# A change to a kernel

A Trainium2 kernel in raw Bass. Each change is traced through the code before it is run; then its result is given, and at the end why.

## The inputs

From the reference program:

~~~python
kernel_name = 'mk_perceiver_d1_seqx_r4_88d1f6'
~~~

The reference program's inputs, by name, type and shape:

~~~text
x: float32 [64, 64, 256]
ctx_1024: float32 [64, 256, 256]
L0_xattn_Wq: float32 [256, 1024]
L0_xattn_Wkv: float32 [256, 2048]
L0_xattn_Wo: float32 [1024, 256]
L0_xattn_bo: float32 [256]
L0_attn_Wq: float32 [256, 256]
L0_attn_Wk: float32 [256, 256]
L0_attn_Wv: float32 [256, 256]
L0_attn_ln_gamma: float32 [256]
L0_attn_ln_beta: float32 [256]
L0_ffn_w1: float32 [1024, 256]
L0_ffn_conv_w: float32 [1024, 1, 3]
L0_ffn_conv_b: float32 [1024]
L0_ffn_w2: float32 [256, 1024]
~~~

## The kernel

This version passes the check below. Parts that the changes do not touch are left out, as marked.

~~~python
from contextlib import ExitStack
import concourse.bass as bass
from concourse import mybir
ALU = mybir.AluOpType
ACT = mybir.ActivationFunctionType
AX = mybir.AxisListType
F32 = mybir.dt.float32
F16 = mybir.dt.float16
BF16 = mybir.dt.bfloat16
P = 128
B, S, NK, D = 64, 64, 256, 256
KD = D // P
HX, EX = 16, 64
INNER = HX * EX
H2, E2 = 16, 16
HID = 1024
NM = HID // P
GB = 4
NG = B // GB
GT = GB * S
QH = HX // 4
STEPS = 16
EPS = 1e-5
MAGIC = 12582912.0
NBANK = 8
BANKED = ("S", "T", "PV", "qp", "q", "lnT", "out", "y", "A2", "Aq", "Ak", "Av", "AS", "AT", "APV",
          "F2", "F3", "F4", "F5", "F6", "WS")
PAIRED = ("T", "PV", "qp", "q", "lnT", "out", "A2", "Aq", "Ak", "Av", "AT", "F2")
EXTRA = [
    ([("qp", 1, 1)], [], [("CX", 3)]),
# ... lines 31 to 35 left out
    ([("qp", 2, 3)], [("Aq",)], [("F3", 2), ("Ak",), ("F3b", 1), ("MK", 0)]),
    ([("qp", 3, 0)], [("out", 0), ("X1a",)], [("F3", 3), ("F3b", 2), ("Av",)]),
    ([("lnT",)], [("qp", 3, 1), ("AS", 0, 0)], [("AS", 0, 1), ("F3b", 3)]),
    ([("q", 4)], [("F4", 0, 0)], [("F4", 0, 1), ("qp", 3, 2), ("AX", 0), ("MK", 1)]),
# ... lines 40 to 42 left out
    ([("q", 5)], [("AT", 1, 0)], [("AT", 1, 1), ("qp", 4, 2), ("CX", 0)]),
    ([("qp", 4, 3)], [("out", 2)], [("CX", 1), ("APV", 1), ("F6",), ("A7",)]),
    ([("qp", 5, 0)], [("A7a",)], [("CX", 2), ("A7b",)]),
]
WEIGHTS = {1: [("W", 0)], 4: [("W", 1)], 8: [("W", 2)], 10: [("W", 3), ("WS", 3)], 13: [("W", 4), ("WS", 4)]}
PROLOGUE = [("X1",), ("X1a",), ("lnT",), ("WQ",), ("q", 0), ("WK",), ("q", 1), ("C0", 0), ("qp", 0, 0), ("qp", 0, 1),
            ("qp", 0, 2), ("qp", 0, 3), ("C0", 1), ("S", 0), ("EX", 0), ("qp", 1, 0), ("RC", 0), ("C0", 2), ("C0", 3)]
def present(e, i):
    cross, nxt, prev, ffn = i < NG, i < NG - 1, 1 <= i <= NG, i >= 2
    k = e[0]
    if k in ("S", "EX", "RC"):
        return cross and (e[1] < STEPS or nxt)
    if k == "T":
        return cross
    if k == "PV":
        return cross if e[1] else prev
    if k in ("qp", "q"):
        return cross and (e[1] < 4 or nxt)
    if k in ("lnT", "X1", "X1a"):
        return nxt
    if k == "CX":
        return nxt if e[1] < 3 else cross and prev
    if k == "out":
        return prev if e[1] == 3 else cross
    if k in ("y", "RB", "XB", "MK") or k[0] == "A":
        return prev
    return ffn
def events(i):
    out = []
    for s in range(STEPS):
        first, second, third = EXTRA[s]
        step = [("S", s + 1)] + first + [("T", s), ("EX", s + 1)] + second + [("RC", s + 1), ("PV", s)] + third
        out += [e for e in step if present(e, i)]
        if i == 0:
            out += WEIGHTS.get(s, [])
    return out
LISTS = {i: events(i) for i in (0, 1, 2, NG - 1, NG, NG + 1)}
FIRST_LOOP, END_LOOP = 2, NG - 1
FULL = [e for e in LISTS[2] if e[0] in BANKED]
_sevens = (-len(FULL)) % NBANK
BANK_OF = {}
# ... lines 84 to 88 left out
PRO_BANK = {}
for _n, _e in enumerate([e for e in PROLOGUE if e[0] in BANKED]):
    PRO_BANK[_e] = _n % NBANK
def freed_by_act(e):
    return e[0] in ("S", "F4", "F5")
def n_full(e):
    return int(e[0] in BANKED)
def n_pair(e):
    return int(e[0] in PAIRED)
def n_moved_d(e):
    return int(e[0] in BANKED and not freed_by_act(e))
def n_moved_a(e):
    return {"EX": 1, "F4b": 2, "F5": 1}.get(e[0], 0)
class Iteration:
    def __init__(self, key, i):
        self.key, self.i = key, i
        self.events = PROLOGUE if key < 0 else LISTS[key]
    def before(self, f, k=0):
# ... lines 107 to 125 left out
    def thru(self, f, e):
        n = self.events.index(e)
        return self.before(f, sum(f(x) for x in self.events[:n + 1]))
    def bank(self, e):
        return PRO_BANK[e] if self.key < 0 else BANK_OF[e]
    def before_key(self):
        order = [-1, 0, 1, 2, NG - 1, NG, NG + 1]
        return 2 if self.key in (2,) else order[order.index(self.key) - 1]
    def before_lists(self):
        return [LISTS[1], LISTS[2]] if self.key == 2 else [PROLOGUE if self.before_key() < 0 else LISTS[self.before_key()]]
    def thru_last(self, f, e):
        return self.before(f, -min(sum(f(y) for y in l[l.index(e) + 1:]) for l in self.before_lists()))
def release_event(e):
    return {"S": ("EX",) + e[1:], "F4": ("F4b",) + e[1:2]}.get(e[0], e)
def bank_free(it, e):
    def last_user(l, banks):
        return next((x for x in reversed(l) if x[0] in BANKED and banks[x] == it.bank(e)), None)
# ... lines 143 to 158 left out
    (f, after), = found.items()
    return f, it.before(f, -min(after))
def program(nc, x, ctx_n, ctx_t, wq, wkT, wv, wo, bo, w2q, w2k, w2v, gamma, beta, w1T, w2T, cw, cb, dist, out):
    with ExitStack() as st:
        def sb(name, shape, dt):
            return st.enter_context(nc.sbuf_tensor(name, shape, dt))
        def sem(name):
            return st.enter_context(nc.semaphore(name))
# ... lines 167 to 175 left out
        ident, identb = sb("ident", [P, P], F32), sb("identb", [P, P], BF16)
        ones = sb("ones", [P, P], F32)
        mask = sb("mask", [P, 8], F16)
        neghalf, magic = sb("neghalf", [P, 2], F32), sb("magic", [P, 1], F32)
# ... lines 180 to 182 left out
        xin, xn = sb("xin", [P, 2, D], F32), sb("xn", [P, 2, D], F32)
# ... lines 184 to 186 left out
        E = sb("E", [P, 2, 2, NK], F32)
# ... lines 188 to 191 left out
        x1 = sb("x1", [P, 2, D], F32)
        an = sb("an", [P, 2, D], F32)
        aT_hi, aT_lo = sb("aT_hi", [P, KD, GT], F16), sb("aT_lo", [P, KD, GT], F16)
        q2_hi, q2_lo = sb("q2_hi", [P, KD, GT], F16), sb("q2_lo", [P, KD, GT], F16)
        k2_hi, k2_lo = sb("k2_hi", [P, KD, GT], F16), sb("k2_lo", [P, KD, GT], F16)
        kd_hi, kd_lo = sb("kd_hi", [P, KD, 2, 8, S], F16), sb("kd_lo", [P, KD, 2, 8, S], F16)
        vd_hi, vd_lo = sb("vd_hi", [P, GB, 8, 2, E2], F16), sb("vd_lo", [P, GB, 8, 2, E2], F16)
        W = sb("W", [P, H2, S], F32)
        nm2, ds2, rd2 = sb("nm2", [P, 2, H2], F32), sb("ds2", [P, 2, H2], F32), sb("rd2", [P, 2, H2], F32)
        p2_hi, p2_lo = sb("p2_hi", [P, 8, P], F16), sb("p2_lo", [P, 8, P], F16)
        on = sb("on", [P, 2, D], F32)
        x2, yo = sb("x2", [P, 2, D], F32), sb("yo", [P, 2, D], F32)
        xh = sb("xh", [P, 2, D], F32)
# ... lines 205 to 207 left out
        nf, nb = sb("nf", [P, HID], F32), sb("nb", [P, HID], BF16)
# ... lines 209 to 212 left out
        stat = {c: dict(bn=sb(f"bn{c}", [P, 2, 6], F32), tmp=sb(f"tmp{c}", [P, 5, 2], F32), nmean=sb(f"nm{c}", [P, 2], F32),
                        veps=sb(f"ve{c}", [P, 2], F32), rstd=sb(f"rs{c}", [P, 2], F32), nmr=sb(f"nr{c}", [P, 2], F32))
                for c in "XAOF"}
        stg = sT[:].rearrange("p a b -> p (a b)")
        wk_st = [o_hi[:].rearrange("p a b c -> p (a b c)").bitcast(F32), o_lo[:].rearrange("p a b c -> p (a b c)").bitcast(F32)]
        ps = [st.enter_context(nc.psum_tensor(f"bank{i}", [P, 512], F32)) for i in range(NBANK)]
        full = sem("bank_full")
        hi_ready = sem("hi_ready")
        moved_d = sem("bank_moved_by_vector")
        moved_a = sem("bank_moved_by_scalar")
        moved = {n_moved_d: moved_d, n_moved_a: moved_a}
        consts, small_in, wq_in, wk_in, wk_split, stage_in, w_hi, w_split, w_steps, w_done = (sem(n) for n in (
            "consts", "small_in", "wq_in", "wk_in", "wk_split", "stage_in", "w_hi", "w_split", "w_steps", "w_done"))
        c_in = [sem("ctx_in0"), sem("ctx_in1")]
        chi, clo = sem("ctx_hi"), sem("ctx_lo")
        x_in, xn_done, xres_in, xres_b = sem("x_in"), sem("xn_done"), sem("xres_in"), sem("xres_biased")
        max_done, exp_done, rden_done, scaled = sem("max_done"), sem("exp_done"), sem("rden_done"), sem("scaled")
        st_ready = {c: sem(f"var_ready{c}") for c in "XAOF"}
        rs_half = {c: sem(f"rstd_ready{c}") for c in "XAOF"}
        rs_ready = {c: sem(f"norm_ready{c}") for c in "XAOF"}
        steps_of = {c: sem(f"steps{c}") for c in "XAOF"}
        an_done, x1_beta = sem("an_done"), sem("x1_beta")
        kdh, kdl = sem("kd_hi_ready"), sem("kd_lo_ready")
        a_max, a_sub, a_exp, a_sum, a_rd = sem("a_max"), sem("a_sub"), sem("a_exp"), sem("a_sum"), sem("a_rd")
        on_n, on_g, x2_done = sem("on_normed"), sem("on_gamma"), sem("x2_done")
# ... lines 238 to 240 left out
        out_in = sem("out_in")
        block = st.enter_context(nc.Block())
        rows2 = lambda t: t.rearrange("(t p) d -> p t d", p=P)
        two = lambda t: t.rearrange("p (k t) -> p k t", k=2)
        def iterations(eng, body):
            body(Iteration(0, 0))
            body(Iteration(1, 1))
            with eng.Fori(FIRST_LOOP, END_LOOP) as i:
                body(Iteration(2, i))
            for k in (NG - 1, NG, NG + 1):
                body(Iteration(k, k))
        @block.sync
        def _(sp):
            sp.dma_start(xin[:], rows2(x[0:GT, :])).then_inc(x_in, 16)
            sp.dma_start(stg[:], wq.rearrange("(k p) e -> p k e", p=P)).then_inc(wq_in, 16)
            for r in range(2):
                for half in range(2):
                    sp.dma_start(wk_st[r][64 * half:64 * half + 64, :],
                                 wkT[r * 512:(r + 1) * 512, :].rearrange("(h e) d -> e h d", e=EX)).then_inc(wk_in, 16)
            def load_ctx(n, buf):
                sp.dma_start(cst[:, buf, 0], ctx_n[n].rearrange("(k p) d -> p k d", p=P)).then_inc(c_in[buf], 16)
                sp.dma_start(cst[:, buf, 1], ctx_t[n].rearrange("(k p) d -> p k d", p=P)).then_inc(c_in[buf], 16)
            load_ctx(0, 0)
            load_ctx(1, 1)
            sp.dma_start(x1[:], rows2(x[0:GT, :])).then_inc(xres_in, 16)
            for n in (2, 3):
                sp.wait_ge(clo, n - 1)
                load_ctx(n, n % 2)
            for dst, src in ((bo_b, bo), (gam, gamma), (bet, beta)):
                sp.dma_start(dst[:], src.rearrange("(a d) -> a d", a=1).broadcast_to([P, D])).then_inc(small_in, 16)
            for dst, src in ((dw, dist), (cws, cw), (cbs, cb)):
                sp.dma_start(dst[:], src).then_inc(small_in, 16)
            def next_ctx(i, b):
                sp.wait_ge(clo, 4 * i + (3 + b))
                load_ctx(4 * i + (4 + b), b % 2)
            def body(it):
                i = it.i
                if present(("X1",), it.key):
                    sp.wait_ge(xn_done, i + 1)
                    sp.dma_start(xin[:], rows2(x[bass.ds((i + 1) * GT, GT), :])).then_inc(x_in, 16)
                if present(("CX", 0), it.key):
                    next_ctx(i, 0)
                    next_ctx(i, 1)
                if it.key == 0:
                    for j, w in enumerate((wv, wo, None, w1T, w2T)):
                        sp.wait_ge(w_split, j + 1)
                        if w is None:
                            for m, ww in enumerate((w2q, w2k, w2v)):
                                sp.dma_start(stg[:, m * 512:(m + 1) * 512], ww.rearrange("(k p) e -> p k e", p=P)).then_inc(stage_in, 16)
                        else:
                            sp.dma_start(stg[:], w.rearrange("(k p) e -> p k e", p=P)).then_inc(stage_in, 16)
                if present(("CX", 0), it.key):
                    next_ctx(i, 2)
                if present(("F6",), it.key):
                    sp.wait_ge(moved_d, it.thru(n_moved_d, ("F6",)))
                    sp.dma_start(rows2(out[bass.ds((i - 2) * GT, GT), :]), yo[:]).then_inc(out_in, 16)
                if present(("CX", 0), it.key):
                    next_ctx(i, 3)
                if present(("A7",), it.key) and it.key < NG:
                    sp.wait_ge(x2_done, i)
                    sp.dma_start(x1[:], rows2(x[bass.ds(i * GT, GT), :])).then_inc(xres_in, 16)
            iterations(sp, body)
            sp.wait_ge(out_in, 16 * NG)
        @block.gpsimd
        def _(pool):
            for t, v in ((ident, 0.0), (identb, 0.0), (ones, 1.0), (neghalf, -0.5), (magic, MAGIC), (vd_hi, 0.0), (vd_lo, 0.0),
                         (mask, 1.0)):
                pool.memset(t[:], v).then_inc(consts, 1)
            pool.wait_ge(consts, 8)
            for m in (ident, identb):
                pool.affine_select(out=m[:], in_=m[:], compare_op=ALU.not_equal, fill=1.0, base=0,
                                   pattern=[[-1, P]], channel_multiplier=1).then_inc(consts, 1)
            pool.affine_select(out=mask[:], in_=mask[:], compare_op=ALU.is_ge, fill=0.0, base=0,
                               pattern=[[-E2, 8]], channel_multiplier=1).then_inc(consts, 1)
            pool.wait_ge(consts, 11)
            pool.affine_select(out=mask[:], in_=mask[:], compare_op=ALU.is_ge, fill=0.0, base=E2 - 1,
                               pattern=[[E2, 8]], channel_multiplier=-1).then_inc(consts, 1)
            def inverse_root(c, n):
                z = stat[c]
                pool.wait_ge(st_ready[c], n + 1)
                pool.tensor_tensor(z["rstd"][:], z["veps"][:], neghalf[:], ALU.pow).then_inc(rs_half[c], 1)
                pool.wait_ge(rs_half[c], n + 1)
                pool.tensor_tensor(z["nmr"][:], z["nmean"][:], z["rstd"][:], ALU.mult).then_inc(rs_ready[c], 1)
            def split_low(n, b):
                pool.wait_ge(chi, n + 1)
                pool.tensor_tensor(c_lo[:, b], cst[:, b % 2], c_hi[:, b], ALU.subtract).then_inc(clo, 1)
            def scale(idx, slot):
                pool.wait_ge(rden_done, idx + 1)
                pool.tensor_tensor(E[:, slot], E[:, slot], rden[:, slot, :].unsqueeze(2).broadcast_to([P, 2, NK]),
                                   ALU.mult).then_inc(scaled, 1)
            def body(it):
                i = it.i
                for e in it.events:
                    k = e[0]
                    if k == "C0":
                        split_low(e[1], e[1])
                    elif k == "RC":
                        scale(16 * i + e[1], e[1] % 2)
                    elif k == "CX":
                        split_low(4 * i + (4 + e[1] if e[1] < 3 else 3), e[1])
                    elif k == "X1":
                        inverse_root("X", i + 1 if it.key >= 0 else 0)
                    elif k == "A1":
                        inverse_root("A", i - 1)
                    elif k == "A7":
                        inverse_root("O", i - 1)
                    elif k == "F1":
                        inverse_root("F", i - 2)
                    elif k == "RB":
                        pool.wait_ge(xres_in, 16 * i)
                        pool.tensor_tensor(x1[:], x1[:], bo_b[:].unsqueeze(1).broadcast_to([P, 2, D]), ALU.add).then_inc(xres_b, 1)
                    elif k == "XB":
                        pool.wait_ge(an_done, i)
                        pool.tensor_tensor(x1[:], x1[:], bet[:].unsqueeze(1).broadcast_to([P, 2, D]), ALU.add).then_inc(x1_beta, 1)
                    elif k == "MK":
                        t = e[1]
                        if t == 0:
                            pool.wait_ge(moved_d, it.thru(n_moved_d, ("Ak",)))
                        else:
                            pool.wait_ge(full, it.thru(n_full, ("AS", 0, 1)))
                        for m in range(KD):
                            last = pool.tensor_tensor(kd_lo[:, m], k2_lo[:, m, t * P:(t + 1) * P].rearrange("p (b k) -> p b k", b=2).unsqueeze(2).broadcast_to([P, 2, 8, S]),
                                                      mask[:].unsqueeze(1).unsqueeze(3).broadcast_to([P, 2, 8, S]), ALU.mult)
                        last.then_inc(kdl, 1)
                    elif k == "AS" and e[2] == 1:
                        pool.wait_ge(a_max, 2 * i + (e[1] - 1))
                        pool.tensor_tensor(W[:], W[:], nm2[:, e[1]].unsqueeze(2).broadcast_to([P, H2, S]), ALU.add).then_inc(a_sub, 1)
                    elif k == "A7b":
                        pool.wait_ge(on_n, i)
                        pool.tensor_tensor(on[:], on[:], gam[:].unsqueeze(1).broadcast_to([P, 2, D]), ALU.mult).then_inc(on_g, 1)
                        pool.wait_ge(on_g, i)
                        pool.tensor_tensor(x2[:], on[:], x1[:], ALU.add).then_inc(x2_done, 1)
# ... lines 373 to 376 left out
        def _(act):
            def normalise(c, n, dst, src, done):
                act.wait_ge(rs_ready[c], n + 1)
                z = stat[c]
                for t in range(2):
                    last = act.activation(dst[:, t, :], src[:, t, :], ACT.Identity, scale=z["rstd"][:, t:t + 1], bias=z["nmr"][:, t:t + 1])
                last.then_inc(done, 1)
            def split_high(b, cnt):
                act.wait_ge(c_in[b % 2], cnt)
                act.activation(c_hi[:, b], cst[:, b % 2], ACT.Copy).then_inc(chi, 1)
            def body(it):
                i = it.i
                for e in it.events:
# ... lines 390 to 428 left out
                    elif k == "Av":
                        for pr in range(2):
                            r = slice(64 * pr, 64 * pr + 64)
                            last = act.activation(vd_hi[r, :, :, pr, :], bank[r, :].rearrange("p (b h e) -> p b h e", b=GB, h=8), ACT.Copy)
                        last.then_inc(hi_ready, 1)
                    elif k == "AT":
                        act.activation(p2_hi[:, 4 * e[2]:4 * e[2] + 4, :], bank[:].rearrange("p (h t) -> p h t", h=4), ACT.Copy).then_inc(hi_ready, 1)
                    elif k == "F2":
                        act.activation(xqT_hi[:], two(bank[:]), ACT.Copy).then_inc(hi_ready, 1)
# ... lines 438 to 497 left out
        def _(dve):
            def statistics(c, src, n):
                z, step, b = stat[c], steps_of[c], 8 * n
                for t in range(2):
                    dve.bn_stats(z["bn"][:, t, :], src[:, t, :]).then_inc(step, 1)
                tmp, bn = z["tmp"], z["bn"]
                dve.wait_ge(step, b + 2)
                dve.tensor_tensor(tmp[:, 0, :], bn[:, :, 1], bn[:, :, 4], ALU.add).then_inc(step, 1)
                dve.tensor_tensor(tmp[:, 1, :], bn[:, :, 1], bn[:, :, 4], ALU.subtract).then_inc(step, 1)
                dve.tensor_tensor(tmp[:, 2, :], bn[:, :, 2], bn[:, :, 5], ALU.add).then_inc(step, 1)
                dve.wait_ge(step, b + 5)
                dve.tensor_scalar(z["nmean"][:], tmp[:, 0, :], -0.5, None, ALU.mult).then_inc(step, 1)
                dve.scalar_tensor_tensor(tmp[:, 3, :], tmp[:, 1, :], 0.25, tmp[:, 1, :], ALU.mult, ALU.mult).then_inc(step, 1)
                dve.tensor_scalar(tmp[:, 4, :], tmp[:, 2, :], 1.0 / D, EPS, ALU.mult, ALU.add).then_inc(step, 1)
                dve.wait_ge(step, b + 8)
                dve.tensor_tensor(z["veps"][:], tmp[:, 3, :], tmp[:, 4, :], ALU.add).then_inc(st_ready[c], 1)
            def split_weight(dst, src, hi, n):
                dve.wait_ge(w_hi, n)
                return dve.tensor_tensor(dst, src, hi, ALU.subtract)
            def body(it):
                i = it.i
                for e in it.events:
# ... lines 520 to 522 left out
                    def low(dst, src, hi):
                        dve.wait_ge(hi_ready, it.thru(n_pair, e))
                        return dve.tensor_tensor(dst, src, hi, ALU.subtract)
# ... lines 526 to 565 left out
                    elif k == "X1":
                        n = i + 1 if it.key >= 0 else 0
                        dve.wait_ge(x_in, 16 * n + 16)
                        statistics("X", xin, n)
                    elif k == "A1":
                        dve.wait_ge(moved_d, it.thru(n_moved_d, ("y", 1)))
                        statistics("A", x1, i - 1)
                    elif k == "A7":
                        dve.wait_ge(moved_d, it.thru(n_moved_d, ("APV", 1)))
                        statistics("O", on, i - 1)
                    elif k == "F1":
                        dve.wait_ge(x2_done, i - 1)
                        statistics("F", x2, i - 2)
                    elif k == "A2":
                        low(aT_lo[:], two(bank[:]), aT_hi[:]).then_inc(moved_d, 1)
                    elif k == "Aq":
                        low(q2_lo[:], two(bank[:]), q2_hi[:]).then_inc(moved_d, 1)
                    elif k == "Ak":
                        if it.key > 1:
                            dve.wait_ge(kdl, 2 * i - 2)
                        low(k2_lo[:], two(bank[:]), k2_hi[:]).then_inc(moved_d, 1)
                    elif k == "MK":
                        t = e[1]
                        for m in range(KD):
                            last = dve.tensor_tensor(kd_hi[:, m], k2_hi[:, m, t * P:(t + 1) * P].rearrange("p (b k) -> p b k", b=2).unsqueeze(2).broadcast_to([P, 2, 8, S]),
                                                     mask[:].unsqueeze(1).unsqueeze(3).broadcast_to([P, 2, 8, S]), ALU.mult)
                        last.then_inc(kdh, 1)
                    elif k == "Av":
                        for pr in range(2):
                            r = slice(64 * pr, 64 * pr + 64)
                            last = low(vd_lo[r, :, :, pr, :], bank[r, :].rearrange("p (b h e) -> p b h e", b=GB, h=8), vd_hi[r, :, :, pr, :])
                        last.then_inc(moved_d, 1)
                    elif k == "AS":
                        t, m = e[1:]
# ... lines 600 to 602 left out
                        if m == 1:
                            dve.wait_ge(moved_d, it.thru(n_moved_d, e))
                            dve.tensor_reduce(nm2[:, t, :], W[:], AX.X, ALU.max, negate=True).then_inc(a_max, 1)
                    elif k == "AT":
                        t, c = e[1:]
                        if c == 0:
                            dve.wait_ge(a_exp, 2 * i + (t - 1))
                            dve.tensor_reduce(ds2[:, t, :], W[:], AX.X, ALU.add).then_inc(a_sum, 1)
                        low(p2_lo[:, 4 * c:4 * c + 4, :], bank[:].rearrange("p (h t) -> p h t", h=4), p2_hi[:, 4 * c:4 * c + 4, :]).then_inc(moved_d, 1)
                        if c == 1:
                            dve.wait_ge(a_sum, 2 * i + (t - 1))
                            dve.reciprocal(rd2[:, t, :], ds2[:, t, :]).then_inc(a_rd, 1)
                    elif k == "APV":
                        t = e[1]
                        dve.wait_ge(full, it.thru(n_full, e))
                        dve.wait_ge(a_rd, 2 * i + (t - 1))
                        dve.tensor_tensor(on[:, t, :].rearrange("p (h e) -> p h e", h=H2), bank[:, 0:D].rearrange("p (h e) -> p h e", h=H2),
                                          rd2[:, t, :].unsqueeze(2).broadcast_to([P, H2, E2]), ALU.mult).then_inc(moved_d, 1)
                    elif k == "F1b":
                        b = 5 * i - 10
# ... lines 623 to 720 left out
        def _(pe):
            def mm3(o, pairs):
                n, k = 3 * len(pairs), 0
                for ah, al, bh, bl in pairs:
                    for a, b in ((ah, bh), (ah, bl), (al, bh)):
                        last = pe.matmul(o, a, b, start=(k == 0), stop=(k == n - 1))
                        k += 1
                return last
            def body(it):
                i = it.i
                def whole(e):
                    pe.wait_ge(moved_d, it.thru(n_moved_d, e))
                for e in it.events:
# ... lines 734 to 845 left out
                    elif k == "AS":
                        t, m = e[1:]
                        if m == 0:
                            whole(("Aq",))
                            pe.wait_ge(kdh, 2 * i + (t - 1))
                            pe.wait_ge(kdl, 2 * i + (t - 1))
                        for j, (qa, ka) in enumerate(((q2_hi, kd_hi), (q2_hi, kd_lo), (q2_lo, kd_hi))):
                            for b2 in range(2):
                                b = 2 * t + b2
                                last = pe.matmul(bank[64 * b2:64 * b2 + 64, :], qa[:, m, b * S:(b + 1) * S],
                                                 ka[:, m, b2].rearrange("p h k -> p (h k)"), start=(j == 0), stop=(j == 2))
# ... lines 857 to 863 left out
                    elif k == "APV":
                        t = e[1]
                        whole(("AT", t, 1))
                        for h in range(8):
                            for j, (pa, va) in enumerate(((p2_hi, vd_hi), (p2_hi, vd_lo), (p2_lo, vd_hi))):
                                for b2 in range(2):
                                    last = pe.matmul(bank[64 * b2:64 * b2 + 64, 32 * h:32 * h + 32], pa[:, h, b2 * S:(b2 + 1) * S],
# ... lines 871 to 898 left out
                    elif k == "WS":
                        j = e[1] - 3
                        pe.wait_ge(w_steps, 6 * j + 1)
                        last = pe.matmul(bank[:, 0:1], ones[:], wsum[:, j:j + 1], start=True, stop=True)
                    last.then_inc(full, 1)
            pe.wait_ge(consts, 12)
            body(Iteration(-1, 0))
            iterations(pe, body)
def kernel(x, ctx_1024, L0_xattn_Wq, L0_xattn_Wkv, L0_xattn_Wo, L0_xattn_bo, L0_attn_Wq, L0_attn_Wk, L0_attn_Wv,
           L0_attn_ln_gamma, L0_attn_ln_beta, L0_ffn_w1, L0_ffn_conv_w, L0_ffn_conv_b, L0_ffn_w2):
    import numpy as _np
    import concourse.bacc as _bacc
    from concourse import mybir as _mybir
    from concourse.bass_utils import run_bass_kernel_spmd as _run
    nc = _bacc.Bacc("TRN2", target_bir_lowering=False, num_devices=1)
    a = lambda v: _np.ascontiguousarray(_np.asarray(v))
    c, kv = a(ctx_1024), a(L0_xattn_Wkv)
    pos = _np.arange(S)
    dist = (_np.abs(pos[None, :] - pos[:, None]) / float(S) * D ** -0.5).astype(_np.float32)
    arrays = {
        "x": a(x).reshape(B * S, D), "ctx_n": c, "ctx_t": a(c.transpose(0, 2, 1)),
        "wq": a(L0_xattn_Wq), "wkT": a(kv[:, :INNER].T), "wv": a(kv[:, INNER:]), "wo": a(L0_xattn_Wo), "bo": a(L0_xattn_bo),
        "w2q": a(a(L0_attn_Wq).T), "w2k": a(a(L0_attn_Wk).T),
        "w2v": a(a(L0_attn_Wv).reshape(H2 // 2, 2, E2, D).transpose(3, 1, 0, 2).reshape(D, D)),
        "gamma": a(L0_attn_ln_gamma), "beta": a(L0_attn_ln_beta),
        "w1T": a(a(L0_ffn_w1).T), "w2T": a(a(L0_ffn_w2).T),
        "cw": a(a(L0_ffn_conv_w)[:, 0].reshape(NM, P, 3).transpose(1, 0, 2)), "cb": a(a(L0_ffn_conv_b).reshape(NM, P).T),
        "dist": _np.concatenate([dist, dist]),
    }
    aps = [nc.dram_tensor("in_" + n, v.shape, _mybir.dt.float32, kind="ExternalInput").ap() for n, v in arrays.items()]
    o = nc.dram_tensor("out_dram", (B * S, D), _mybir.dt.float32, kind="ExternalOutput").ap()
    program(nc, *aps, o)
    r = _run(nc, [{"in_" + n: v for n, v in arrays.items()}], core_ids=[0])
    return r.results[0]["out_dram"].reshape(B, S, D)
~~~

## The check

Each version is built for the chip and then run in the instruction-level simulator with its race detector on. The run must end, and the outputs must be finite and agree with the reference within bounds. A version can fail by a data race, a semaphore race, a deadlock, NaN or inf, wrong values, a read of memory that it has not written, or a refusal by the build. The simulator fills memory that was never written with NaN and refuses most reads of bytes that still belong to an earlier tile.

## Change 1, to the kernel above

~~~diff
--- before.py
+++ after.py
@@ -27,22 +27,22 @@
           "F2", "F3", "F4", "F5", "F6", "WS")
 PAIRED = ("T", "PV", "qp", "q", "lnT", "out", "A2", "Aq", "Ak", "Av", "AT", "F2")
 EXTRA = [
-    ([("qp", 1, 1)], [], [("CX", 3)]),
+    ([("qp", 1, 1)], [], [("X0",), ("LX", 0), ("CX", 3), ("LX", 1)]),
     ([("q", 2)], [("out", 3), ("F1",)], [("qp", 1, 2), ("F1a",), ("RB",)]),
     ([("qp", 1, 3)], [("y", 0)], [("F1b",)]),
     ([("y", 1)], [("F2",)], [("qp", 2, 0), ("A1",)]),
     ([("F3", 0)], [("qp", 2, 1), ("A1a",)], [("XB",)]),
     ([("A2",)], [("F3", 1), ("F3b", 0)], [("q", 3), ("qp", 2, 2), ("X1",)]),
-    ([("qp", 2, 3)], [("Aq",)], [("F3", 2), ("Ak",), ("F3b", 1), ("MK", 0)]),
+    ([("qp", 2, 3)], [("Aq",)], [("F3", 2), ("Ak",), ("F3b", 1)]),
     ([("qp", 3, 0)], [("out", 0), ("X1a",)], [("F3", 3), ("F3b", 2), ("Av",)]),
     ([("lnT",)], [("qp", 3, 1), ("AS", 0, 0)], [("AS", 0, 1), ("F3b", 3)]),
-    ([("q", 4)], [("F4", 0, 0)], [("F4", 0, 1), ("qp", 3, 2), ("AX", 0), ("MK", 1)]),
+    ([("q", 4)], [("F4", 0, 0)], [("F4", 0, 1), ("qp", 3, 2), ("AX", 0)]),
     ([("qp", 3, 3)], [("out", 1), ("F4b", 0)], [("AT", 0, 0), ("AT", 0, 1), ("F4", 1, 0), ("F4", 1, 1), ("F4c", 0)]),
     ([("AS", 1, 0)], [("AS", 1, 1), ("F4b", 1)], [("F5", 0), ("qp", 4, 0), ("F4c", 1)]),
     ([("qp", 4, 1)], [("APV", 0)], [("AX", 1), ("F5", 1)]),
-    ([("q", 5)], [("AT", 1, 0)], [("AT", 1, 1), ("qp", 4, 2), ("CX", 0)]),
+    ([("q", 5)], [("AT", 1, 0)], [("AT", 1, 1), ("qp", 4, 2), ("CX", 0), ("LX", 2)]),
     ([("qp", 4, 3)], [("out", 2)], [("CX", 1), ("APV", 1), ("F6",), ("A7",)]),
-    ([("qp", 5, 0)], [("A7a",)], [("CX", 2), ("A7b",)]),
+    ([("qp", 5, 0)], [("A7a",)], [("CX", 2), ("A7b",), ("LX", 3)]),
 ]
 WEIGHTS = {1: [("W", 0)], 4: [("W", 1)], 8: [("W", 2)], 10: [("W", 3), ("WS", 3)], 13: [("W", 4), ("WS", 4)]}
 PROLOGUE = [("X1",), ("X1a",), ("lnT",), ("WQ",), ("q", 0), ("WK",), ("q", 1), ("C0", 0), ("qp", 0, 0), ("qp", 0, 1),
@@ -58,13 +58,13 @@
         return cross if e[1] else prev
     if k in ("qp", "q"):
         return cross and (e[1] < 4 or nxt)
-    if k in ("lnT", "X1", "X1a"):
+    if k in ("lnT", "X0", "X1", "X1a", "LX"):
         return nxt
     if k == "CX":
         return nxt if e[1] < 3 else cross and prev
     if k == "out":
         return prev if e[1] == 3 else cross
-    if k in ("y", "RB", "XB", "MK") or k[0] == "A":
+    if k in ("y", "RB", "XB") or k[0] == "A":
         return prev
     return ffn
 def events(i):
@@ -174,13 +174,14 @@
         bo_b, gam, bet = sb("bo_b", [P, D], F32), sb("gam", [P, D], F32), sb("bet", [P, D], F32)
         dw = sb("dw", [P, S], F32)
         ident, identb = sb("ident", [P, P], F32), sb("identb", [P, P], BF16)
-        ones = sb("ones", [P, P], F32)
-        mask = sb("mask", [P, 8], F16)
-        neghalf, magic = sb("neghalf", [P, 2], F32), sb("magic", [P, 1], F32)
+        magic = sb("magic", [P, 1], F32)
+        neg1, deps, fourd, neghalf = (sb(n, [P, 2], F32) for n in ("neg1", "deps", "fourd", "neghalf"))
         wsum, wsc, winv = sb("wsum", [P, 2], F32), sb("wsc", [P, 2], F32), sb("winv", [P, 2], F32)
         cst = sb("cst", [P, 2, 2, 2, 256], F32)
         c_hi, c_lo = sb("c_hi", [P, GB, 2, 2, 256], F16), sb("c_lo", [P, GB, 2, 2, 256], F16)
-        xin, xn = sb("xin", [P, 2, D], F32), sb("xn", [P, 2, D], F32)
+        xin = sb("xin", [P, 2, D], F32)
+        rows = sb("rows", [P, 2, D], F32)
+        xh = an = xn = on = rows
         xT_hi, xT_lo = sb("xT_hi", [P, KD, GT], F16), sb("xT_lo", [P, KD, GT], F16)
         qs = sb("qs", [P, 2, QH, GT], F16)
         qp_hi, qp_lo = sb("qp_hi", [P, 2, KD, GB, QH, S], F16), sb("qp_lo", [P, 2, KD, GB, QH, S], F16)
@@ -190,18 +191,15 @@
         o_hi, o_lo = sb("o_hi", [P, 2, KD * QH, GT], F16), sb("o_lo", [P, 2, KD * QH, GT], F16)
         oT_hi, oT_lo = sb("oT_hi", [P, 8, GT], F16), sb("oT_lo", [P, 8, GT], F16)
         x1 = sb("x1", [P, 2, D], F32)
-        an = sb("an", [P, 2, D], F32)
         aT_hi, aT_lo = sb("aT_hi", [P, KD, GT], F16), sb("aT_lo", [P, KD, GT], F16)
         q2_hi, q2_lo = sb("q2_hi", [P, KD, GT], F16), sb("q2_lo", [P, KD, GT], F16)
         k2_hi, k2_lo = sb("k2_hi", [P, KD, GT], F16), sb("k2_lo", [P, KD, GT], F16)
-        kd_hi, kd_lo = sb("kd_hi", [P, KD, 2, 8, S], F16), sb("kd_lo", [P, KD, 2, 8, S], F16)
-        vd_hi, vd_lo = sb("vd_hi", [P, GB, 8, 2, E2], F16), sb("vd_lo", [P, GB, 8, 2, E2], F16)
+        kd_hi, kd_lo = sb("kd_hi", [P, 8, KD, GT], F16), sb("kd_lo", [P, 8, KD, GT], F16)
+        vd_hi, vd_lo = sb("vd_hi", [P, GB, 8, 2, E2 + 1], F16), sb("vd_lo", [P, GB, 8, 2, E2 + 1], F16)
         W = sb("W", [P, H2, S], F32)
-        nm2, ds2, rd2 = sb("nm2", [P, 2, H2], F32), sb("ds2", [P, 2, H2], F32), sb("rd2", [P, 2, H2], F32)
+        nm2, rd2 = sb("nm2", [P, 2, H2], F32), sb("rd2", [P, 2, H2], F32)
         p2_hi, p2_lo = sb("p2_hi", [P, 8, P], F16), sb("p2_lo", [P, 8, P], F16)
-        on = sb("on", [P, 2, D], F32)
         x2, yo = sb("x2", [P, 2, D], F32), sb("yo", [P, 2, D], F32)
-        xh = sb("xh", [P, 2, D], F32)
         xqT_hi, xqT_lo = sb("xqT_hi", [P, KD, GT], F16), sb("xqT_lo", [P, KD, GT], F16)
         cv, th = sb("cv", [P, 2, 2, GT], F32), sb("th", [P, 2, GT], F32)
         sT = sb("sT", [P, NM, GT], F32)
@@ -210,9 +208,12 @@
         am, inv, sc = sb("am", [P, 2], F32), sb("inv", [P, 2], F32), sb("sc", [P, 2], F32)
         am2, amx = sb("am2", [P, 2, 2], F32), sb("amx", [P, 2], F32)
         inv2, rc2, sc2, c2 = sb("inv2", [P, 2], F32), sb("rc2", [P, 2], F32), sb("sc2", [P, 2], F32), sb("c2", [P, 2], F32)
-        stat = {c: dict(bn=sb(f"bn{c}", [P, 2, 6], F32), tmp=sb(f"tmp{c}", [P, 5, 2], F32), nmean=sb(f"nm{c}", [P, 2], F32),
-                        veps=sb(f"ve{c}", [P, 2], F32), rstd=sb(f"rs{c}", [P, 2], F32), nmr=sb(f"nr{c}", [P, 2], F32))
-                for c in "XAOF"}
+        stat = {}
+        for c in "XAOF":
+            z = sb(f"stat{c}", [P, 22], F32)
+            stat[c] = dict(bn=z[:, 0:12].rearrange("p (t s) -> p t s", t=2), tmp=z[:, 12:18].rearrange("p (s t) -> p s t", t=2),
+                           rstd=z[:, 18:20], nmr=z[:, 20:22])
+        ones = nf[:, 0:P]
         stg = sT[:].rearrange("p a b -> p (a b)")
         wk_st = [o_hi[:].rearrange("p a b c -> p (a b c)").bitcast(F32), o_lo[:].rearrange("p a b c -> p (a b c)").bitcast(F32)]
         ps = [st.enter_context(nc.psum_tensor(f"bank{i}", [P, 512], F32)) for i in range(NBANK)]
@@ -227,13 +228,12 @@
         chi, clo = sem("ctx_hi"), sem("ctx_lo")
         x_in, xn_done, xres_in, xres_b = sem("x_in"), sem("xn_done"), sem("xres_in"), sem("xres_biased")
         max_done, exp_done, rden_done, scaled = sem("max_done"), sem("exp_done"), sem("rden_done"), sem("scaled")
-        st_ready = {c: sem(f"var_ready{c}") for c in "XAOF"}
-        rs_half = {c: sem(f"rstd_ready{c}") for c in "XAOF"}
+        st_ready = {c: sem(f"stats_ready{c}") for c in "XAOF"}
         rs_ready = {c: sem(f"norm_ready{c}") for c in "XAOF"}
         steps_of = {c: sem(f"steps{c}") for c in "XAOF"}
         an_done, x1_beta = sem("an_done"), sem("x1_beta")
-        kdh, kdl = sem("kd_hi_ready"), sem("kd_lo_ready")
-        a_max, a_sub, a_exp, a_sum, a_rd = sem("a_max"), sem("a_sub"), sem("a_exp"), sem("a_sum"), sem("a_rd")
+        kd_in = sem("kd_in")
+        a_max, a_sub, a_exp, a_rd = sem("a_max"), sem("a_sub"), sem("a_exp"), sem("a_rd")
         on_n, on_g, x2_done = sem("on_normed"), sem("on_gamma"), sem("x2_done")
         xh_done, f_steps, xq_done = sem("xh_done"), sem("f_steps"), sem("xq_done")
         conv_mid, tap, tanh_done, s_done = sem("conv_mid"), sem("conv_tap"), sem("tanh_done"), sem("s_done")
@@ -275,13 +275,9 @@
                 load_ctx(4 * i + (4 + b), b % 2)
             def body(it):
                 i = it.i
-                if present(("X1",), it.key):
-                    sp.wait_ge(xn_done, i + 1)
-                    sp.dma_start(xin[:], rows2(x[bass.ds((i + 1) * GT, GT), :])).then_inc(x_in, 16)
-                if present(("CX", 0), it.key):
-                    next_ctx(i, 0)
-                    next_ctx(i, 1)
                 if it.key == 0:
+                    next_ctx(0, 0)
+                    next_ctx(0, 1)
                     for j, w in enumerate((wv, wo, None, w1T, w2T)):
                         sp.wait_ge(w_split, j + 1)
                         if w is None:
@@ -289,38 +285,63 @@
                                 sp.dma_start(stg[:, m * 512:(m + 1) * 512], ww.rearrange("(k p) e -> p k e", p=P)).then_inc(stage_in, 16)
                         else:
                             sp.dma_start(stg[:], w.rearrange("(k p) e -> p k e", p=P)).then_inc(stage_in, 16)
-                if present(("CX", 0), it.key):
-                    next_ctx(i, 2)
-                if present(("F6",), it.key):
-                    sp.wait_ge(moved_d, it.thru(n_moved_d, ("F6",)))
-                    sp.dma_start(rows2(out[bass.ds((i - 2) * GT, GT), :]), yo[:]).then_inc(out_in, 16)
-                if present(("CX", 0), it.key):
-                    next_ctx(i, 3)
-                if present(("A7",), it.key) and it.key < NG:
-                    sp.wait_ge(x2_done, i)
-                    sp.dma_start(x1[:], rows2(x[bass.ds(i * GT, GT), :])).then_inc(xres_in, 16)
+                for e in it.events:
+                    k = e[0]
+                    if k == "X0":
+                        sp.wait_ge(xn_done, i + 1)
+                        sp.dma_start(xin[:], rows2(x[bass.ds((i + 1) * GT, GT), :])).then_inc(x_in, 16)
+                    elif k == "LX" and (it.key > 0 or e[1] > 1):
+                        next_ctx(i, e[1])
+                    elif k == "Ak":
+                        sp.wait_ge(moved_d, it.thru(n_moved_d, e))
+                        for h in range(8):
+                            r = slice(E2 * h, E2 * h + E2)
+                            sp.dma_start(kd_hi[r, h], k2_hi[r]).then_inc(kd_in, 16)
+                            sp.dma_start(kd_lo[r, h], k2_lo[r]).then_inc(kd_in, 16)
+                    elif k == "F6":
+                        sp.wait_ge(moved_d, it.thru(n_moved_d, e))
+                        sp.dma_start(rows2(out[bass.ds((i - 2) * GT, GT), :]), yo[:]).then_inc(out_in, 16)
+                    elif k == "A7b" and it.key < NG:
+                        sp.wait_ge(x2_done, i)
+                        if it.key == 2:
+                            sp.wait_ge(out_in, 16 * i - 16)
+                        sp.dma_start(x1[:], rows2(x[bass.ds(i * GT, GT), :])).then_inc(xres_in, 16)
             iterations(sp, body)
             sp.wait_ge(out_in, 16 * NG)
         @block.gpsimd
         def _(pool):
-            for t, v in ((ident, 0.0), (identb, 0.0), (ones, 1.0), (neghalf, -0.5), (magic, MAGIC), (vd_hi, 0.0), (vd_lo, 0.0),
-                         (mask, 1.0)):
+            stat_const = ((neg1, -1.0), (deps, D * EPS), (fourd, 4.0 / D), (neghalf, -0.5))
+            for t, v in ((ident, 0.0), (identb, 0.0), (ones, 1.0), (magic, MAGIC), (vd_hi, 0.0), (vd_lo, 0.0), (kd_hi, 0.0), (kd_lo, 0.0)) + stat_const:
                 pool.memset(t[:], v).then_inc(consts, 1)
-            pool.wait_ge(consts, 8)
+            pool.wait_ge(consts, 12)
             for m in (ident, identb):
                 pool.affine_select(out=m[:], in_=m[:], compare_op=ALU.not_equal, fill=1.0, base=0,
                                    pattern=[[-1, P]], channel_multiplier=1).then_inc(consts, 1)
-            pool.affine_select(out=mask[:], in_=mask[:], compare_op=ALU.is_ge, fill=0.0, base=0,
-                               pattern=[[-E2, 8]], channel_multiplier=1).then_inc(consts, 1)
-            pool.wait_ge(consts, 11)
-            pool.affine_select(out=mask[:], in_=mask[:], compare_op=ALU.is_ge, fill=0.0, base=E2 - 1,
-                               pattern=[[E2, 8]], channel_multiplier=-1).then_inc(consts, 1)
+            for pr in range(2):
+                pool.wait_ge(consts, 14 + pr)
+                pool.memset(vd_hi[64 * pr:64 * pr + 64, :, :, pr, E2:E2 + 1], 1.0).then_inc(consts, 1)
+            pool.wait_ge(consts, 16)
             def inverse_root(c, n):
-                z = stat[c]
+                z, step, b = stat[c], steps_of[c], 9 * n
+                bn, tmp = z["bn"], z["tmp"]
+                tt = lambda o, a, b, op: pool.tensor_tensor(o, a, b, op)
                 pool.wait_ge(st_ready[c], n + 1)
-                pool.tensor_tensor(z["rstd"][:], z["veps"][:], neghalf[:], ALU.pow).then_inc(rs_half[c], 1)
-                pool.wait_ge(rs_half[c], n + 1)
-                pool.tensor_tensor(z["nmr"][:], z["nmean"][:], z["rstd"][:], ALU.mult).then_inc(rs_ready[c], 1)
+                tt(tmp[:, 0, :], bn[:, :, 1], bn[:, :, 4], ALU.add).then_inc(step, 1)
+                tt(tmp[:, 1, :], bn[:, :, 1], bn[:, :, 4], ALU.subtract).then_inc(step, 1)
+                tt(tmp[:, 2, :], bn[:, :, 2], deps[:], ALU.add).then_inc(step, 1)
+                pool.wait_ge(step, b + 3)
+                tt(tmp[:, 2, :], tmp[:, 2, :], bn[:, :, 5], ALU.add).then_inc(step, 1)
+                tt(tmp[:, 1, :], tmp[:, 1, :], tmp[:, 1, :], ALU.mult).then_inc(step, 1)
+                tt(tmp[:, 0, :], tmp[:, 0, :], neg1[:], ALU.mult).then_inc(step, 1)
+                pool.wait_ge(step, b + 6)
+                tt(tmp[:, 2, :], tmp[:, 2, :], fourd[:], ALU.mult).then_inc(step, 1)
+                pool.wait_ge(step, b + 7)
+                tt(tmp[:, 2, :], tmp[:, 2, :], tmp[:, 1, :], ALU.add).then_inc(step, 1)
+                pool.wait_ge(step, b + 8)
+                tt(tmp[:, 2, :], tmp[:, 2, :], neghalf[:], ALU.pow).then_inc(step, 1)
+                pool.wait_ge(step, b + 9)
+                tt(z["rstd"][:], tmp[:, 2, :], tmp[:, 2, :], ALU.add)
+                tt(z["nmr"][:], tmp[:, 0, :], tmp[:, 2, :], ALU.mult).then_inc(rs_ready[c], 1)
             def split_low(n, b):
                 pool.wait_ge(chi, n + 1)
                 pool.tensor_tensor(c_lo[:, b], cst[:, b % 2], c_hi[:, b], ALU.subtract).then_inc(clo, 1)
@@ -352,16 +373,6 @@
                     elif k == "XB":
                         pool.wait_ge(an_done, i)
                         pool.tensor_tensor(x1[:], x1[:], bet[:].unsqueeze(1).broadcast_to([P, 2, D]), ALU.add).then_inc(x1_beta, 1)
-                    elif k == "MK":
-                        t = e[1]
-                        if t == 0:
-                            pool.wait_ge(moved_d, it.thru(n_moved_d, ("Ak",)))
-                        else:
-                            pool.wait_ge(full, it.thru(n_full, ("AS", 0, 1)))
-                        for m in range(KD):
-                            last = pool.tensor_tensor(kd_lo[:, m], k2_lo[:, m, t * P:(t + 1) * P].rearrange("p (b k) -> p b k", b=2).unsqueeze(2).broadcast_to([P, 2, 8, S]),
-                                                      mask[:].unsqueeze(1).unsqueeze(3).broadcast_to([P, 2, 8, S]), ALU.mult)
-                        last.then_inc(kdl, 1)
                     elif k == "AS" and e[2] == 1:
                         pool.wait_ge(a_max, 2 * i + (e[1] - 1))
                         pool.tensor_tensor(W[:], W[:], nm2[:, e[1]].unsqueeze(2).broadcast_to([P, H2, S]), ALU.add).then_inc(a_sub, 1)
@@ -429,7 +440,7 @@
                     elif k == "Av":
                         for pr in range(2):
                             r = slice(64 * pr, 64 * pr + 64)
-                            last = act.activation(vd_hi[r, :, :, pr, :], bank[r, :].rearrange("p (b h e) -> p b h e", b=GB, h=8), ACT.Copy)
+                            last = act.activation(vd_hi[r, :, :, pr, 0:E2], bank[r, :].rearrange("p (b h e) -> p b h e", b=GB, h=8), ACT.Copy)
                         last.then_inc(hi_ready, 1)
                     elif k == "AT":
                         act.activation(p2_hi[:, 4 * e[2]:4 * e[2] + 4, :], bank[:].rearrange("p (h t) -> p h t", h=4), ACT.Copy).then_inc(hi_ready, 1)
@@ -496,21 +507,10 @@
             iterations(act, body)
         @block.vector
         def _(dve):
-            def statistics(c, src, n):
-                z, step, b = stat[c], steps_of[c], 8 * n
+            def statistics(c, src):
                 for t in range(2):
-                    dve.bn_stats(z["bn"][:, t, :], src[:, t, :]).then_inc(step, 1)
-                tmp, bn = z["tmp"], z["bn"]
-                dve.wait_ge(step, b + 2)
-                dve.tensor_tensor(tmp[:, 0, :], bn[:, :, 1], bn[:, :, 4], ALU.add).then_inc(step, 1)
-                dve.tensor_tensor(tmp[:, 1, :], bn[:, :, 1], bn[:, :, 4], ALU.subtract).then_inc(step, 1)
-                dve.tensor_tensor(tmp[:, 2, :], bn[:, :, 2], bn[:, :, 5], ALU.add).then_inc(step, 1)
-                dve.wait_ge(step, b + 5)
-                dve.tensor_scalar(z["nmean"][:], tmp[:, 0, :], -0.5, None, ALU.mult).then_inc(step, 1)
-                dve.scalar_tensor_tensor(tmp[:, 3, :], tmp[:, 1, :], 0.25, tmp[:, 1, :], ALU.mult, ALU.mult).then_inc(step, 1)
-                dve.tensor_scalar(tmp[:, 4, :], tmp[:, 2, :], 1.0 / D, EPS, ALU.mult, ALU.add).then_inc(step, 1)
-                dve.wait_ge(step, b + 8)
-                dve.tensor_tensor(z["veps"][:], tmp[:, 3, :], tmp[:, 4, :], ALU.add).then_inc(st_ready[c], 1)
+                    last = dve.bn_stats(stat[c]["bn"][:, t, :], src[:, t, :])
+                last.then_inc(st_ready[c], 1)
             def split_weight(dst, src, hi, n):
                 dve.wait_ge(w_hi, n)
                 return dve.tensor_tensor(dst, src, hi, ALU.subtract)
@@ -566,34 +566,26 @@
                     elif k == "X1":
                         n = i + 1 if it.key >= 0 else 0
                         dve.wait_ge(x_in, 16 * n + 16)
-                        statistics("X", xin, n)
+                        statistics("X", xin)
                     elif k == "A1":
                         dve.wait_ge(moved_d, it.thru(n_moved_d, ("y", 1)))
-                        statistics("A", x1, i - 1)
+                        statistics("A", x1)
                     elif k == "A7":
                         dve.wait_ge(moved_d, it.thru(n_moved_d, ("APV", 1)))
-                        statistics("O", on, i - 1)
+                        statistics("O", on)
                     elif k == "F1":
                         dve.wait_ge(x2_done, i - 1)
-                        statistics("F", x2, i - 2)
+                        statistics("F", x2)
                     elif k == "A2":
                         low(aT_lo[:], two(bank[:]), aT_hi[:]).then_inc(moved_d, 1)
                     elif k == "Aq":
                         low(q2_lo[:], two(bank[:]), q2_hi[:]).then_inc(moved_d, 1)
                     elif k == "Ak":
-                        if it.key > 1:
-                            dve.wait_ge(kdl, 2 * i - 2)
                         low(k2_lo[:], two(bank[:]), k2_hi[:]).then_inc(moved_d, 1)
-                    elif k == "MK":
-                        t = e[1]
-                        for m in range(KD):
-                            last = dve.tensor_tensor(kd_hi[:, m], k2_hi[:, m, t * P:(t + 1) * P].rearrange("p (b k) -> p b k", b=2).unsqueeze(2).broadcast_to([P, 2, 8, S]),
-                                                     mask[:].unsqueeze(1).unsqueeze(3).broadcast_to([P, 2, 8, S]), ALU.mult)
-                        last.then_inc(kdh, 1)
                     elif k == "Av":
                         for pr in range(2):
                             r = slice(64 * pr, 64 * pr + 64)
-                            last = low(vd_lo[r, :, :, pr, :], bank[r, :].rearrange("p (b h e) -> p b h e", b=GB, h=8), vd_hi[r, :, :, pr, :])
+                            last = low(vd_lo[r, :, :, pr, 0:E2], bank[r, :].rearrange("p (b h e) -> p b h e", b=GB, h=8), vd_hi[r, :, :, pr, 0:E2])
                         last.then_inc(moved_d, 1)
                     elif k == "AS":
                         t, m = e[1:]
@@ -605,18 +597,14 @@
                             dve.tensor_reduce(nm2[:, t, :], W[:], AX.X, ALU.max, negate=True).then_inc(a_max, 1)
                     elif k == "AT":
                         t, c = e[1:]
-                        if c == 0:
-                            dve.wait_ge(a_exp, 2 * i + (t - 1))
-                            dve.tensor_reduce(ds2[:, t, :], W[:], AX.X, ALU.add).then_inc(a_sum, 1)
                         low(p2_lo[:, 4 * c:4 * c + 4, :], bank[:].rearrange("p (h t) -> p h t", h=4), p2_hi[:, 4 * c:4 * c + 4, :]).then_inc(moved_d, 1)
-                        if c == 1:
-                            dve.wait_ge(a_sum, 2 * i + (t - 1))
-                            dve.reciprocal(rd2[:, t, :], ds2[:, t, :]).then_inc(a_rd, 1)
                     elif k == "APV":
                         t = e[1]
                         dve.wait_ge(full, it.thru(n_full, e))
+                        pv = bank[:, 0:H2 * (E2 + 1)].rearrange("p (h e) -> p h e", h=H2)
+                        dve.reciprocal(rd2[:, t, :], pv[:, :, E2]).then_inc(a_rd, 1)
                         dve.wait_ge(a_rd, 2 * i + (t - 1))
-                        dve.tensor_tensor(on[:, t, :].rearrange("p (h e) -> p h e", h=H2), bank[:, 0:D].rearrange("p (h e) -> p h e", h=H2),
+                        dve.tensor_tensor(on[:, t, :].rearrange("p (h e) -> p h e", h=H2), pv[:, :, 0:E2],
                                           rd2[:, t, :].unsqueeze(2).broadcast_to([P, H2, E2]), ALU.mult).then_inc(moved_d, 1)
                     elif k == "F1b":
                         b = 5 * i - 10
@@ -847,13 +835,12 @@
                         t, m = e[1:]
                         if m == 0:
                             whole(("Aq",))
-                            pe.wait_ge(kdh, 2 * i + (t - 1))
-                            pe.wait_ge(kdl, 2 * i + (t - 1))
+                            pe.wait_ge(kd_in, 256 * i)
                         for j, (qa, ka) in enumerate(((q2_hi, kd_hi), (q2_hi, kd_lo), (q2_lo, kd_hi))):
                             for b2 in range(2):
                                 b = 2 * t + b2
                                 last = pe.matmul(bank[64 * b2:64 * b2 + 64, :], qa[:, m, b * S:(b + 1) * S],
-                                                 ka[:, m, b2].rearrange("p h k -> p (h k)"), start=(j == 0), stop=(j == 2))
+                                                 ka[:, :, m, b * S:(b + 1) * S], start=(j == 0), stop=(j == 2))
                     elif k == "AT":
                         t, c = e[1:]
                         if c == 0:
@@ -864,10 +851,11 @@
                     elif k == "APV":
                         t = e[1]
                         whole(("AT", t, 1))
+                        n = 2 * (E2 + 1)
                         for h in range(8):
                             for j, (pa, va) in enumerate(((p2_hi, vd_hi), (p2_hi, vd_lo), (p2_lo, vd_hi))):
                                 for b2 in range(2):
-                                    last = pe.matmul(bank[64 * b2:64 * b2 + 64, 32 * h:32 * h + 32], pa[:, h, b2 * S:(b2 + 1) * S],
+                                    last = pe.matmul(bank[64 * b2:64 * b2 + 64, n * h:n * h + n], pa[:, h, b2 * S:(b2 + 1) * S],
                                                      va[:, 2 * t + b2, h].rearrange("p a e -> p (a e)"), start=(j == 0), stop=(j == 2))
                     elif k == "F3":
                         kk2 = e[1]
@@ -901,7 +889,7 @@
                         pe.wait_ge(w_steps, 6 * j + 1)
                         last = pe.matmul(bank[:, 0:1], ones[:], wsum[:, j:j + 1], start=True, stop=True)
                     last.then_inc(full, 1)
-            pe.wait_ge(consts, 12)
+            pe.wait_ge(consts, 16)
             body(Iteration(-1, 0))
             iterations(pe, body)
 def kernel(x, ctx_1024, L0_xattn_Wq, L0_xattn_Wkv, L0_xattn_Wo, L0_xattn_bo, L0_attn_Wq, L0_attn_Wk, L0_attn_Wv,
~~~

### Trace

1. The diff, hunk by hunk.
- `EXTRA`: adds events `X0`, `LX` and drops `MK`. `present`: `X0` and `LX` follow `nxt`; `MK` goes.
- SBUF: `mask` goes; `neg1`, `deps`, `fourd` come; `xh = an = xn = on = rows`; `kd_*` becomes [P, 8, KD, GT]; `vd_*` gains a 17th column; `ds2` goes; `stat` is packed in 22 columns; `ones = nf[:, 0:P]`.
- Semaphores: `rs_half`, `kdh`, `kdl`, `a_sum` go; `kd_in` comes.
- SP body: key 0 runs two context loads and the weight loads, then an event loop issues `X0`, `LX`, `Ak`, `F6`, `A7b` DMAs.
- Pool: constants are recounted, the statistics arithmetic moves into `inverse_root`, `MK` goes.
- ACT: `Av` writes columns 0:E2.
- DVE: `statistics` shrinks, `MK` goes, the softmax sum moves into the `APV` bank.
- PE: `AS` waits `kd_in` and reads the new `kd` layout, `APV` is 34 columns per head pair, `consts` becomes 16.

2. Shared `rows`. Do the four uses overlap? Writes per iteration are `F1a` (step 1), `F1b` on DVE (2), `A1a` (4), `X1a` (7), `APV` on DVE (12, 14), then `A7a`/`A7b` (15). F2, A2 and lnT are PAIRED, so ACT's copy of each bank comes, in ACT's order, before its next normalise. DVE's lnT `low` waits `hi_ready` before APV writes. The next `F1a` waits `rs_ready["F"]`, which follows `x2_done` from `A7b`. ACT's and DVE's F1a/F1b internals are left out. On the printed lines the uses are separated.

3. `inverse_root`. The old variance was (M1+M2)/D + EPS + 0.25·(m1−m2)². The new `tmp[2]` is (M1+D·EPS+M2)·4/D + (m1−m2)², four times that, and `pow` −0.5 gives rstd/2. Then `rstd` is the sum of two halves, and `nmr` = −(m1+m2)·rstd/2. Both match. Increments per call are 3+3+1+1+1 = 9, with waits b+3, b+6, b+7, b+8, b+9 and b = 9n. For n=0 that ends at 9; for n=1 it starts from 9 and ends at 18. Pool dependents are separated by waits, as the Trainium skill's GPSIMD engine page asks where cores differ.

4. Is `bn` overwritten by DVE for n+1 while Pool reads n? For X, `x_in` follows `xn_done`, which ACT raises after `rs_ready`. For F, `x2_done` comes from Pool after its earlier F1. For O, ACT's later `hi_ready` values follow A7a. The A path runs through `RB` on Pool. Each is ordered, subject to the left-out `y` lines.

5. Constants. There are 12 memsets (8 plus 4), two `affine_select` for 14, then two `vd_hi` memsets behind waits of 14 and 15, for 16. PE waits 16. Only `vd_hi` holds the ones column and `vd_lo` keeps 0 there, so column E2 accumulates the sum of p2_hi+p2_lo. `kd` blocks off the diagonal are zeroed. `ones` is read by `WS`, an event of iteration 0 alone, and FFN events start at i=2. The unseen W lines could touch `nf`, so that stays unjudged.

6. `kd_in`. `Ak` issues 16 DMAs of 16, so 256 per iteration from i=1; PE waits `256 * i`, which is the full total. Each copies `k2[r]` of shape [16, KD, GT] into `kd[r, h]`, same shape. The rewrite in iteration i+1 waits `moved_d` through `Ak`, after PE's previous AS. ACT's overwrite of `k2_hi` waits for PE's `Ak`, after PE waited `kd_in`. Closed.

7. SP order inside key 0. The removed code began with
`if present(("X1",), it.key): sp.wait_ge(xn_done, i + 1)` and the `xin` DMA, ahead of the weights. Now the body starts with `if it.key == 0: next_ctx(0, 0)`, `next_ctx(0, 1)`, then `for j, w in enumerate((wv, wo, None, w1T, w2T)): sp.wait_ge(w_split, j + 1)`. Only after all five loads does `for e in it.events` reach `X0`, even though `X0` is listed at step 0. Does anyone need that `xin` load before the five weights have been consumed?

8. The values. Before the body, `x_in` gets 16 from the first DMA. In iteration 0, `X1` is present (`nxt`: 0 < NG−1 = 15) at the end of step 5. There DVE runs `n = i + 1` = 1 and `dve.wait_ge(x_in, 16 * n + 16)`, i.e. 32. The second 16 comes only from the `X0` DMA.

9. The weights. `stg` is one buffer, first holding wq. SP's wait for `w_split` 1 is for wq, 2 for wv (`W` 0, step 1), 3 for wo (`W` 1, step 4), 4 for the w2 trio (`W` 2, step 8), 5 for w1T (`WS` 3, step 10). `WEIGHTS = {1: ..., 4: ..., 8: ..., 10: ..., 13: ...}` appends these at the ends of those steps. So at j=3 SP needs `W` 2, at step 8, past `X1` at step 5.

10. Could `W` 2 be split by an engine that is not held up? `split_weight` is a DVE helper, and DVE walks `it.events` in order, so it stands at `X1`. ACT is caught also: `X1a` at step 7 waits `rs_ready["X"]` ≥ 2, which needs Pool, which needs `st_ready["X"]` ≥ 2 from that same DVE `X1`. Pool stops at its step 5 `X1`, and PE's transposes at step 8 (`lnT`) lack `xn`. The `W` event bodies are left out, but DVE, ACT and Pool all stand before step 8 in printed code, and the `w_split` count follows from reusing `stg`. DVE's in-order queue gives no way round its own wait.

11. Could another queue supply `x_in`? The printed DMAs on it are the initial one and `X0`, both SP's. The cycle is: SP at `w_split` ≥ 4 → DVE at step 8 → DVE `X1` at `x_in` ≥ 32 → SP's `X0`. Nothing opens it, and it does not depend on timing.

12. Remaining places, briefly. `next_ctx(0, 0)` and `(0, 1)` wait `clo` 3 and 4, met by the prologue's `C0` events, so SP does get to the weights. The x1 reload's extra `out_in` wait, 16·i − 16 at key 2, comes after the F6 store of i−2 (total 16·(i−1)), so it is satisfiable. `APV` uses 272 columns of a 512-column bank; all inside. The matmul's moving operand `ka[:, :, m, ...]` is [P, 8, 64], 512 elements with a stepped free dimension, within the 512-column limit.

13. Weighing. The statistics, `kd_in`, `rows` and ones-column changes hold on the printed lines. The certain fault is the SP order in iteration 0: the weight loop is ahead of the `xin` load that DVE needs at step 5, while the loop needs step 8 to finish. It holds on every schedule and is met before any output is stored. The forecast is a hang.

Verdict before the run: it deadlocks (chance of passing: 4 in 100).

### Result

The version deadlocked.

~~~text
DeadlockException: Deadlock detected!
simulate(): machine quiescent with 65 timeline(s) still parked — deadlock:
  core 0 I-2204: parked on SemWait { wait: SyncWait { sync_type: semaphore, id: 118, ant_name: Some("x_in"), wait_mode: sem_ge_imm, wait_value: Some(32), wait_reg: None }, receive_overhead_ns: 7 }
[cut]
~~~

## Trying a fix

Steps 7 to 11 found this fault. The printed part of the message parks I-2204 on "x_in" at 32, the threshold of DVE's X1 in iteration 0; the other timelines are cut. A repair must issue that xin load before SP's first weight wait.

~~~diff
--- before.py
+++ after.py
@@ -277,4 +277,6 @@
                 i = it.i
                 if it.key == 0:
+                    sp.wait_ge(xn_done, 1)
+                    sp.dma_start(xin[:], rows2(x[GT:2 * GT, :])).then_inc(x_in, 16)
                     next_ctx(0, 0)
                     next_ctx(0, 1)
@@ -288,5 +290,5 @@
                 for e in it.events:
                     k = e[0]
-                    if k == "X0":
+                    if k == "X0" and it.key > 0:
                         sp.wait_ge(xn_done, i + 1)
                         sp.dma_start(xin[:], rows2(x[bass.ds((i + 1) * GT, GT), :])).then_inc(x_in, 16)
~~~

The prologue's `X1a` meets `xn_done` 1, so SP issues the second xin load before any `w_split` wait, and `x_in` reaches 32. The guard prevents a second issue, so later iterations keep their counts. The order matches the passing version. The remaining risk is a fault that the deadlock hid, chiefly left-out weight lines touching `nf` or left-out readers of the shared `rows`; the printed waits look sound. Chance of passing: 83 in 100.

The patched version passed the check.

The run confirms that the cycle is gone and that no fault behind it shows in the simulator; the patched version was not run on a chip. The patch cures the fault and gives up only the listed place of `X0` in iteration 0. The cause's "before SP's first weight wait" is too strict: `w_split` 3 needs only `("W", 1)`, at step 4, so a place before the wait for 4 also serves. The forecast's `X1a` rests on left-out ACT lines.

## Why change 1 failed

The rule comes from the code: each engine meets its waits in its own program order, so a load placed behind a wait cannot release an engine that needs the load before it can do what that wait depends on. The kernel before the change kept to it by issuing the `X1` load ahead of the weight loop. A chip would hang too (not run): the Trainium skill's page on debugging hangs lists an unsatisfiable set of semaphore waits as a cause.

The trace in hindsight. The forecast of a hang was borne out with the cause given. Steps 7 to 11 decided it and hold.

In step 2 the ACT bodies of `F1a`, `A1a`, `X1a` and `A7a` are left out, so those four writes are inferred. Step 10 says that DVE, ACT and Pool all stand before step 8 in printed code; that is so for DVE and Pool, but ACT's `X1a` body is left out, as are the `W` bodies on which the step also rested. DVE's own wait closes the cycle without ACT. Step 4 rested on the `y` lines, step 5 on the weight lines that might touch `nf`.

The deadlock itself settles only the SP order. The pass of the patched version supports the other parts, as a whole and in the simulator.

To carry over. When work on a queue is put in another order, list each wait that it now meets first and check that no engine needed to satisfy that wait is itself waiting, directly or through other engines, for something issued later on the same queue.
